# Adjacency aggregation with layer norms, then a chunked LSTM with gated sums

A Trainium2 kernel in raw Bass, and a series of changes to it. Each change is traced through the code, then its result is given.

The sync queue streams the adjacency in 20 blocks of 500 columns, each as 20 pieces through the four slots of `raw`. The scalar queue rounds each half piece into `a_hi`, the vector queue subtracts to get `a_lo`, and the tensor queue adds three matmuls per 128-row chunk into `psG`; block 0 also builds `item_hi` and `item_lo` from the item features, four chunks at a time. Two layer norms per block share the bank `psN`, and the result of the second, plus one, goes into `u`. An LSTM then runs 250 chunks side by side for 48 warm-up and 40 counted steps, and a check on the states handed from chunk to chunk selects a sequential redo if they disagree. Each queue has its own program, and counted semaphores order accesses between and within the queues.

## The inputs

The reference program's inputs, by name, type and shape:

~~~text
x: float32 [10000, 128]
adj: float32 [10000, 10000]
L0_gnn_item_feat: float32 [10000, 128]
L0_gnn_W_item: float32 [128, 128]
L0_gnn_b_item: float32 [128]
L0_gnn_W_user: float32 [128, 128]
L0_gnn_b_user: float32 [128]
L0_ffn_W_ih: float32 [512, 128]
L0_ffn_W_hh: float32 [512, 128]
L0_ffn_b_ih: float32 [512]
L0_ffn_b_hh: float32 [512]
L0_ffn_W_lin: float32 [2, 128]
L0_ffn_b_lin: float32 [2]
L0_ffn_fw_att: float32 [1, 128]
L0_ffn_bw_att: float32 [1, 128]
~~~

## The kernel

This version passes the check below.

~~~python
from contextlib import ExitStack
import concourse.bass as bass
from concourse import mybir
P = 128
N = 10000
HID = 128
NB = 20
BW = N // NB
CH = N // P
TAIL = N - CH * P
PIECES = 20
SIZES = [CH // PIECES + (r < CH % PIECES) for r in range(PIECES)]
STARTS = [sum(SIZES[:r]) for r in range(PIECES)]
MAXC = max(SIZES)
RAW = 4
CUT = 4
HALF = 2
HALVES = 2 * PIECES
LAST = PIECES - 1
assert PIECES % RAW == 0 and HALVES % CUT == 0 and SIZES[LAST] < MAXC == 2 * HALF
SUB = 4
SW = BW // SUB
QUADS = (CH + 1 + 3) // 4
AHEAD = 3
PARTS = (0, 1, 4, 8, 12, 16, QUADS)
EPS = 1e-5
K = 250
L = N // K
W = 48
STEPS = W + L
OUTS = 25
OW = N // OUTS
HANDOVER_TOL = 2.0 ** -19
assert OW % L == 0 and W % 2 == 0 and L % 2 == 0
GATES = (1, 0, 2, 3)
AT = dict(relu=1, x1=2, bias=2, centre2=3, copy2=5, var2=5, eps2=7, diag2=8, bcast2=9, norm2=11,
          centre1=12, copy1=14, var1=14, eps1=16, diag1=17, bcast1=18, norm1=19,
          store=9, load=11, wx=10)
def program(nc, xT, itemT, adj_main, adj_tail, w_itemT, b_item, w_userT, b_user, w_ihT, w_hhT,
            b_ih, b_hh, w_linT, b_lin, fw, bw, out):
    f32 = mybir.dt.float32
    f32r = mybir.dt.float32r
    i32 = mybir.dt.int32
    ALU = mybir.AluOpType
    ACT = mybir.ActivationFunctionType
    ds = bass.ds
    x1_dram = nc.dram_tensor("x1_copy", (P, N), f32).ap()
    ctx = ExitStack()
    with ctx:
        def sb(name, shape, dt=f32, where=ctx):
            return where.enter_context(nc.sbuf_tensor(name, shape, dt))
        def pb(name, shape, where=ctx):
            return where.enter_context(nc.psum_tensor(name, shape, f32))
        def sem(name):
            return ctx.enter_context(nc.semaphore(name))
        u = sb("u", [P, W + N])
        centre = sb("centre", [P, P])
        ident = sb("ident", [P, P])
        ones = sb("ones", [P, P])
        mean_col = sb("mean_col", [P, 1])
        minus_half = sb("minus_half", [P, 1])
        inv_rows = sb("inv_rows", [2, P])
        wi = sb("wi", [P, HID])
        wu = sb("wu", [P, HID])
        bi = sb("bi", [P, HID])
        bu = sb("bu", [P, 1])
        wx = sb("wx", [P, 4 * HID])
        wh = sb("wh", [P, 4 * HID])
        wl = sb("wl", [P, 2])
        bl = sb("bl", [P, 2])
        wdc = sb("wdc", [P, 1])
        thr0 = sb("thr0", [P, 1])
        thr = sb("thr", [P, 1])
        fwc = sb("fwc", [P, 1])
        bwc = sb("bwc", [P, 1])
        hfw = sb("hfw", [P, 1])
        dfb = sb("dfb", [P, 1])
        mbw = sb("mbw", [P, 1])
        okmin = sb("okmin", [P, 1])
        flag = sb("flag", [P, 1], i32)
        total = sb("total", [P, 1])
        first = ExitStack()
        item_hi = sb("item_hi", [P, (CH + 1) * HID], f32r, first)
        item_lo = sb("item_lo", [P, (CH + 1) * HID], f32r, first)
        raw = sb("raw", [P, RAW, MAXC * BW], f32, first)
        a_hi = sb("a_hi", [P, CUT, HALF * BW], f32r, first)
        a_lo = sb("a_lo", [P, CUT, HALF * BW], f32r, first)
        xb = sb("xb", [P, 2, BW], f32, first)
        v = sb("v", [P, BW], f32, first)
        xc = sb("xc", [P, BW], f32, first)
        sq = sb("sq", [P, BW], f32, first)
        un = sb("un", [P, BW], f32, first)
        rl = un
        bb = sb("bb", [2, 4 * HID], f32, first)
        diag = sb("diag", [SW, SUB, SW], f32, first)
        var = sb("var", [SW, SUB], f32, first)
        rstd = sb("rstd", [SW, SUB], f32, first)
        psG = pb("psG", [P, 2, 512], first)
        psN = pb("psN", [P, 512], first)
        psI = pb("psI", [P, 2, 512], first)
        psW = pb("psW", [P, 512], first)
        first.close()
        x1 = sb("x1", [P, N])
        y = sb("y", [P, N])
        gt = sb("gt", [P, 4, K])
        fc = sb("fc", [P, K])
        ig = sb("ig", [P, K])
        C = sb("C", [P, K])
        H = sb("H", [P, 2, K])
        th = sb("th", [P, K])
        H0 = sb("H0", [P, K])
        C0 = sb("C0", [P, K])
        dif = sb("dif", [P, 2 * (K - 1)])
        wd = sb("wd", [P, HID])
        gh = sb("gh", [P, 2, K])
        run = sb("run", [P, 2, K])
        run_c = sb("run_c", [P, K])
        own = sb("own", [P, K])
        both = sb("both", [P, K])
        cum = sb("cum", [P, K + 1])
        shift = sb("shift", [P, K])
        g_gh = sb("g_gh", [P, BW])
        g_cum = sb("g_cum", [P, BW + 1])
        psZ = pb("psZ", [P, 8, 512])
        wi_in = sem("wi_in")
        w_in = sem("w_in")
        wx_in = sem("wx_in")
        x_in = [sem("x_in0"), sem("x_in1")]
        item_in = [sem(f"item_in{i}") for i in range(len(PARTS) - 1)]
        raw_in = [sem(f"raw_in{s}") for s in range(RAW)]
        xb_in = sem("xb_in")
        hi_ready = sem("hi_ready")
        lo_ready = sem("lo_ready")
        halves_done = sem("halves_done")
        x1_stored = sem("x1_stored")
        const_ready = sem("const_ready")
        wx_psum = sem("wx_psum")
        prep = sem("prep")
        dfb_ready = sem("dfb_ready")
        wd_ready = sem("wd_ready")
        item_psum = sem("item_psum")
        item_sum = sem("item_sum")
        item_hi_ready = sem("item_hi_ready")
        item_ready = sem("item_ready")
        v_ready = sem("v_ready")
        relu_done = sem("relu_done")
        x1_ready = sem("x1_ready")
        ln_centred = sem("ln_centred")
        ln_squared = sem("ln_squared")
        ln_var = sem("ln_var")
        ln_eps = sem("ln_eps")
        ln_rstd = sem("ln_rstd")
        ln_diag = sem("ln_diag")
        ln_bcast = sem("ln_bcast")
        ln_out = sem("ln_out")
        u_ready = sem("u_ready")
        x1_back = sem("x1_back")
        zeroed = sem("zeroed")
        z_ready = sem("z_ready")
        t_ready = sem("t_ready")
        parts = sem("parts")
        c_ready = sem("c_ready")
        th_ready = sem("th_ready")
        h_ready = sem("h_ready")
        bound = sem("bound")
        d_ready = sem("d_ready")
        gated = sem("gated")
        own_ready = sem("own_ready")
        run_ready = sem("run_ready")
        run_c_ready = sem("run_c_ready")
        both_ready = sem("both_ready")
        y_ready = sem("y_ready")
        check = sem("check")
        ok_sum = sem("ok_sum")
        flag_ready = sem("flag_ready")
        cum_ready = sem("cum_ready")
        g_z = sem("g_z")
        g_t = sem("g_t")
        g_parts = sem("g_parts")
        g_c = sem("g_c")
        g_th = sem("g_th")
        g_h = sem("g_h")
        g_hist = sem("g_hist")
        g_d = sem("g_d")
        g_out = sem("g_out")
        g_terms = sem("g_terms")
        g_end = sem("g_end")
        total_ready = sem("total_ready")
        shift_ready = sem("shift_ready")
        out_ready_v = sem("out_ready_v")
        out_ready_p = sem("out_ready_p")
        out_done = sem("out_done")
        def cols(c0, n=1):
            return slice(c0 * BW, (c0 + n) * BW)
        def half_cols(r, h):
            n = HALF if h == 0 else SIZES[r] - HALF + (r == LAST)
            return n * BW, h * HALF * BW
        def by_pool(f):
            return f % 3 == 2
        def chunks_of(t, f):
            return t[:, f * OW:(f + 1) * OW].rearrange("p (k l) -> p k l", l=L)
        def shift_of(f):
            k = OW // L
            return shift[:, f * k:(f + 1) * k].unsqueeze(2).to_broadcast([P, k, L])
        block = ctx.enter_context(nc.Block())
        @block.sync
        def _(sp):
            def load_items(i):
                c0, c1 = 4 * PARTS[i] * P, min(4 * PARTS[i + 1] * P, N)
                sp.dma_start(u[:, W + c0:W + c1], itemT[:, c0:c1]).then_inc(item_in[i], 16)
            load_items(0)
            load_items(1)
            def load_block(j, wait=True, move=True, prefetch=True, items={}):
                for r in range(PIECES):
                    if wait or r >= RAW:
                        sp.wait_ge(lo_ready, HALVES * j + 2 * (r - RAW + 1))
                    sp.dma_start(raw[:, r % RAW, 0:SIZES[r] * BW],
                                 adj_main[j, :, STARTS[r] * BW:(STARTS[r] + SIZES[r]) * BW])\
                        .then_inc(raw_in[r % RAW], 16)
                    if r == LAST:
                        sp.dma_start(raw[0:TAIL, r % RAW, SIZES[r] * BW:(SIZES[r] + 1) * BW], adj_tail[j])\
                            .then_inc(raw_in[r % RAW], 16)
                    for i in items.get(r, ()):
                        load_items(i)
                    if move and r == AT["store"]:
                        sp.wait_ge(x1_ready, j)
                        sp.dma_start(x1_dram[:, ds((j - 1) * BW, BW)], xb[:, (j + 1) % 2, :])\
                            .then_inc(x1_stored, 16)
                    if move and prefetch and r == AT["load"]:
                        sp.wait_ge(x1_stored, 16 * j)
                        sp.wait_ge(ln_centred, 2 * j + 1)
                        sp.dma_start(xb[:, (j + 1) % 2, :], xT[:, ds((j + 1) * BW, BW)]).then_inc(xb_in, 16)
            load_block(0, wait=False, move=False, items={0: (2,), 2: (3,), 3: (4, 5)})
            with nc.sync.Fori(1, NB - 1) as j:
                load_block(j)
            load_block(NB - 1, prefetch=False)
            sp.wait_ge(x1_ready, NB)
            sp.wait_ge(x1_stored, 16 * (NB - 1))
            sp.dma_start(x1_dram[:, cols(NB - 1)], xb[:, (NB - 1) % 2, :]).then_inc(x1_stored, 16)
            sp.wait_ge(x1_stored, 16 * NB)
            sp.wait_ge(u_ready, NB)
            sp.dma_start(x1[:, :], x1_dram).then_inc(x1_back, 16)
            by_v = by_p = 0
            for f in range(OUTS):
                if by_pool(f):
                    by_p += 1
                    sp.wait_ge(out_ready_p, by_p)
                else:
                    by_v += 1
                    sp.wait_ge(out_ready_v, by_v)
                sp.dma_start(out[:, f * OW:(f + 1) * OW], y[:, f * OW:(f + 1) * OW]).then_inc(out_done, 16)
            sp.wait_ge(out_done, 16 * OUTS)
        @block.gpsimd
        def _(pool):
            pool.memset(ident[:, :], 0.0).then_inc(const_ready, 1)
            pool.memset(centre[:, :], -1.0 / HID).then_inc(const_ready, 1)
            pool.memset(ones[:, :], 1.0).then_inc(const_ready, 1)
            pool.memset(mean_col[:, :], 1.0 / HID).then_inc(const_ready, 1)
            pool.memset(minus_half[:, :], -0.5).then_inc(const_ready, 1)
            pool.memset(inv_rows[:, :], 1.0 / HID).then_inc(const_ready, 1)
            pool.memset(u[:, 0:W], 0.0).then_inc(const_ready, 1)
            pool.wait_ge(const_ready, 7)
            for m, d in ((ident, 1.0), (centre, 1.0 - 1.0 / HID)):
                pool.affine_select(out=m[:, :], in_=m[:, :], compare_op=ALU.not_equal, fill=d,
                                   base=0, pattern=[[-1, P]], channel_multiplier=1)\
                    .then_inc(const_ready, 1)
            def inv_std(m):
                pool.wait_ge(ln_eps, m + 1)
                pool.tensor_tensor(rstd[:, :], var[:, :], minus_half[0:SW, :].to_broadcast([SW, SUB]),
                                   ALU.pow).then_inc(ln_rstd, 1)
            def plus_one(j):
                pool.wait_ge(ln_out, j + 1)
                pool.tensor_tensor(u[:, ds(W + j * BW, BW)], un[:, :],
                                   ones[:, 0:1].to_broadcast([P, BW]), ALU.add).then_inc(u_ready, 1)
            inv_std(0)
            inv_std(1)
            with nc.gpsimd.Fori(1, NB - 1) as j:
                inv_std(2 * j)
                plus_one(j - 1)
                inv_std(2 * j + 1)
            inv_std(2 * (NB - 1))
            plus_one(NB - 2)
            inv_std(2 * NB - 1)
            plus_one(NB - 1)
            def chunk_sum(s, par, first=False):
                pool.wait_ge(gated, s + 1)
                if not first:
                    pool.wait_ge(run_ready, s + 1)
                    pool.wait_ge(run_c_ready, s)
                pool.tensor_tensor(run[:, 1 - par, :], run[:, par, :], gh[:, par, :], ALU.add)\
                    .then_inc(run_ready, 1)
                pool.wait_ge(run_c_ready, s + 1)
                pool.wait_ge(own_ready, s + 1)
                if not first:
                    pool.wait_ge(y_ready, s)
                pool.tensor_tensor(both[:, :], own[:, :], run_c[:, :], ALU.add).then_inc(both_ready, 1)
                pool.wait_ge(both_ready, s + 1)
                pool.tensor_tensor(y[:, ds(s, K, L)], x1[:, ds(s, K, L)], both[:, :], ALU.add)\
                    .then_inc(y_ready, 1)
            pool.memset(run[:, 0, :], 0.0).then_inc(run_ready, 1)
            pool.wait_ge(x1_back, 16)
            pool.wait_ge(run_ready, 1)
            chunk_sum(0, 0, first=True)
            chunk_sum(1, 1)
            with nc.gpsimd.Fori(1, L // 2) as i:
                chunk_sum(2 * i, 0)
                chunk_sum(2 * i + 1, 1)
            pool.wait_ge(y_ready, L)
            pool.wait_ge(shift_ready, 1)
            for f in range(OUTS):
                if by_pool(f):
                    pool.tensor_tensor(chunks_of(y, f), chunks_of(y, f), shift_of(f), ALU.add)\
                        .then_inc(out_ready_p, 1)
        @block.scalar
        def _(act):
            act.dma_start(wi[:, :], w_itemT).then_inc(wi_in, 16)
            act.dma_start(bi[:, :], b_item[0:1, :].to_broadcast([P, HID])).then_inc(wi_in, 16)
            act.dma_start(xb[:, 0, :], xT[:, cols(0)]).then_inc(x_in[0], 16)
            act.dma_start(wx[:, :], w_ihT).then_inc(wx_in, 16)
            act.dma_start(bb[0:1, :], b_ih).then_inc(wx_in, 16)
            act.dma_start(bb[1:2, :], b_hh).then_inc(wx_in, 16)
            act.dma_start(wu[:, :], w_userT).then_inc(w_in, 16)
            act.dma_start(bu[:, :], b_user).then_inc(w_in, 16)
            act.dma_start(wh[:, :], w_hhT).then_inc(w_in, 16)
            act.dma_start(wl[:, :], w_linT).then_inc(w_in, 16)
            act.dma_start(bl[:, :], b_lin[0:1, :].to_broadcast([P, 2])).then_inc(w_in, 16)
            act.dma_start(fwc[:, :], fw).then_inc(w_in, 16)
            act.dma_start(bwc[:, :], bw).then_inc(w_in, 16)
            act.dma_start(xb[:, 1, :], xT[:, cols(1)]).then_inc(x_in[1], 16)
            def relu(j):
                act.wait_ge(halves_done, HALVES * (j + 1))
                if isinstance(j, int) and j == NB - 1:
                    act.wait_ge(u_ready, j)
                else:
                    act.wait_ge(v_ready, j + 2)
                nc.scalar.activation(rl[:, :], psG[:, j % 2, 0:BW], ACT.Relu, bias=bu[:, 0:1])\
                    .then_inc(relu_done, 1)
            def copy_square(m, reader, count):
                act.wait_ge(ln_centred, m + 1)
                if reader is not None:
                    act.wait_ge(reader, count)
                nc.scalar.activation(xc[:, :], psN[:, 0:BW], ACT.Copy)
                nc.scalar.activation(sq[:, :], psN[:, 0:BW], ACT.Square).then_inc(ln_squared, 1)
            def split_hi(j, r, h, wait=True):
                s = 2 * r + h
                n, at = half_cols(r, h)
                per_block = PIECES // RAW + (r % RAW == LAST % RAW)
                arrived = 16 * (per_block * j + r // RAW + 1 + (r == LAST))
                if h == 0:
                    act.wait_ge(raw_in[r % RAW], arrived)
                if wait or s >= CUT:
                    act.wait_ge(halves_done, HALVES * j + (s - CUT + 1))
                nc.scalar.activation(a_hi[:, s % CUT, 0:n], raw[:, r % RAW, at:at + n], ACT.Copy)\
                    .then_inc(hi_ready, 1)
            def body(j, wait=True, has2=True, has1=True, items=False):
                for r in range(PIECES):
                    split_hi(j, r, 0, wait)
                    split_hi(j, r, 1, wait)
                    if items and r + 1 < QUADS:
                        item_hi_part(r + 1)
                    if has2 and r == AT["relu"]:
                        relu(j - 1)
                    if has2 and r == AT["copy2"]:
                        copy_square(2 * j, v_ready, j + 1)
                    if has1 and r == AT["copy1"]:
                        copy_square(2 * j + 1, ln_out if has2 else v_ready, j if has2 else 1)
            def item_hi_part(q):
                act.wait_ge(item_sum, q + 1)
                n = min(4, CH + 1 - 4 * q) * HID
                src = u[:, W + 4 * q * P:W + 4 * q * P + n] if q < QUADS - 1 else sq[:, 0:n]
                nc.scalar.activation(item_hi[:, 4 * q * HID:4 * q * HID + n], src, ACT.Copy)\
                    .then_inc(item_hi_ready, 1)
            item_hi_part(0)
            copy_square(0, None, 0)
            body(0, wait=False, has2=False, items=True)
            with nc.scalar.Fori(1, NB - 1) as j:
                body(j)
            body(NB - 1, has1=False)
            relu(NB - 1)
            copy_square(2 * NB - 1, ln_out, NB - 1)
            def lstm(n, par):
                for i, q in enumerate(GATES):
                    act.wait_ge(z_ready, 4 * n + i + 1)
                    nc.scalar.activation(gt[:, q, :], psZ[:, 4 * par + q, 0:K], ACT.Tanh).then_inc(t_ready, 1)
                act.wait_ge(c_ready, n + 1)
                nc.scalar.activation(th[:, :], C[:, :], ACT.Tanh, scale=0.5).then_inc(th_ready, 1)
            def scale_run(s, par):
                act.wait_ge(run_ready, s + 1)
                if not (isinstance(s, int) and s == 0):
                    act.wait_ge(both_ready, s)
                nc.scalar.activation(run_c[:, :], run[:, par, :], ACT.Copy, scale=dfb[:, 0:1])\
                    .then_inc(run_c_ready, 1)
            with nc.scalar.Fori(0, W // 2) as i:
                lstm(2 * i, 0)
                lstm(2 * i + 1, 1)
            lstm(W, 0)
            lstm(W + 1, 1)
            act.wait_ge(dfb_ready, 1)
            scale_run(0, 0)
            with nc.scalar.Fori(1, L // 2) as i:
                lstm(W + 2 * i, 0)
                scale_run(2 * i - 1, 1)
                lstm(W + 2 * i + 1, 1)
                scale_run(2 * i, 0)
            scale_run(L - 1, 1)
            act.wait_ge(flag_ready, 1)
            redo = act.value_load(flag[0:1, 0:1], min_val=0, max_val=1)
            with act.If(redo > 0):
                with nc.scalar.Fori(0, N) as t:
                    act.wait_ge(g_z, t + 1)
                    nc.scalar.activation(gt[:, 0, 0:4], psZ[:, 0, 0:4], ACT.Tanh).then_inc(g_t, 1)
                    act.wait_ge(g_c, t + 1)
                    nc.scalar.activation(th[:, 0:1], C[:, 0:1], ACT.Tanh, scale=0.5).then_inc(g_th, 1)
        @block.tensor
        def _(pe):
            def centre_rows(j, reader, count):
                if reader is not None:
                    pe.wait_ge(reader, count)
                pe.matmul(psN[:, 0:BW], centre[:, :], xb[:, j % 2, :], start=True, stop=True)\
                    .then_inc(ln_centred, 1)
            def variance(m):
                pe.wait_ge(ln_squared, m + 1)
                for s in range(SUB):
                    last = pe.matmul(psN[0:SW, s:s + 1], sq[:, s * SW:(s + 1) * SW], mean_col[:, :],
                                     start=True, stop=True)
                last.then_inc(ln_var, 1)
            def broadcast(m):
                pe.wait_ge(ln_diag, m + 1)
                pe.matmul(psN[:, 0:BW], ones[0:SW, :], diag[:, :, :].rearrange("p s w -> p (s w)"),
                          start=True, stop=True).then_inc(ln_bcast, 1)
            def body(j, has2=True, has1=True, items=False):
                bank = psG[:, j % 2, 0:BW]
                for r in range(PIECES):
                    if items:
                        if r + AHEAD < QUADS:
                            item_quad(r + AHEAD)
                        pe.wait_ge(item_ready, (STARTS[r] + SIZES[r] - 1 + (r == LAST)) // 4 + 1)
                    for h in range(2):
                        s = 2 * r + h
                        pe.wait_ge(lo_ready, HALVES * j + s + 1)
                        for i in range(half_cols(r, h)[0] // BW):
                            c = STARTS[r] + h * HALF + i
                            rows = P if c < CH else TAIL
                            hi = a_hi[0:rows, s % CUT, i * BW:(i + 1) * BW]
                            lo = a_lo[0:rows, s % CUT, i * BW:(i + 1) * BW]
                            w_hi = item_hi[0:rows, c * HID:(c + 1) * HID]
                            w_lo = item_lo[0:rows, c * HID:(c + 1) * HID]
                            pe.matmul(bank, w_hi, hi, start=(c == 0), stop=False)
                            pe.matmul(bank, w_hi, lo, start=False, stop=False)
                            last = pe.matmul(bank, w_lo, hi, start=False, stop=(c == CH))
                        last.then_inc(halves_done, 1)
                    if items and r == 0:
                        broadcast(0)
                    if items and r == AT["wx"]:
                        pe.wait_ge(wx_in, 48)
                        pe.matmul(psW[:, :], centre[:, :], wx[:, :], start=True, stop=False)
                        pe.matmul(psW[:, :], inv_rows[:, :], bb[:, :], start=False, stop=True).then_inc(wx_psum, 1)
                    if items and r == AT["bias"]:
                        pe.wait_ge(w_in, 16 * 7)
                    if r == AT["bias"]:
                        pe.wait_ge(v_ready, j + 1)
                        pe.matmul(bank, wu[:, :], v[:, :], start=False, stop=False)
                    if has2 and r == AT["centre2"]:
                        pe.wait_ge(x1_ready, j)
                        centre_rows(j - 1, v_ready, j + 1)
                    if has2 and r == AT["var2"]:
                        variance(2 * j)
                    if has2 and r == AT["bcast2"]:
                        broadcast(2 * j)
                    if has1 and r == AT["centre1"]:
                        if has2:
                            pe.wait_ge(xb_in, 16 * j)
                        else:
                            pe.wait_ge(x_in[1], 16)
                        centre_rows(j + 1, ln_out if has2 else v_ready, j if has2 else 1)
                    if has1 and r == AT["var1"]:
                        variance(2 * j + 1)
                    if has1 and r == AT["bcast1"]:
                        broadcast(2 * j + 1)
            def item_quad(q):
                if q == 0:
                    pe.wait_ge(wi_in, 32)
                if q in PARTS:
                    pe.wait_ge(item_in[PARTS.index(q)], 16)
                if q >= 2:
                    pe.wait_ge(item_sum, q - 1)
                for c in range(4 * q, min(4 * q + 4, CH + 1)):
                    rows = P if c < CH else TAIL
                    last = pe.matmul(psI[0:rows, q % 2, (c % 4) * HID:(c % 4 + 1) * HID],
                                     u[:, W + c * P:W + c * P + rows], wi[:, :], start=True, stop=True)
                last.then_inc(item_psum, 1)
            pe.wait_ge(const_ready, 9)
            item_quad(0)
            item_quad(1)
            pe.wait_ge(x_in[0], 16)
            centre_rows(0, None, 0)
            item_quad(2)
            variance(0)
            body(0, has2=False, items=True)
            with nc.tensor.Fori(1, NB - 1) as j:
                body(j)
            body(NB - 1, has1=False)
            pe.wait_ge(x1_ready, NB)
            centre_rows(NB - 1, ln_out, NB - 1)
            variance(2 * NB - 1)
            broadcast(2 * NB - 1)
            def lstm(n, par, first_two=False, main=0):
                if not first_two:
                    pe.wait_ge(t_ready, 4 * n - 4)
                for q in GATES:
                    if main == 3 and q == GATES[-1]:
                        pe.wait_ge(gated, n - W - 1)
                    pe.matmul(psZ[:, 4 * par + q, 0:K], wx[:, q * HID:(q + 1) * HID], u[:, ds(n, K, L)],
                              start=True, stop=False)
                pe.wait_ge(h_ready, n + 1)
                for q in GATES:
                    pe.matmul(psZ[:, 4 * par + q, 0:K], wh[:, q * HID:(q + 1) * HID], H[:, par, :],
                              start=False, stop=True).then_inc(z_ready, 1)
                if main >= 2:
                    logits(par)
            def logits(par):
                pe.matmul(psZ[:, 4 * (1 - par) + GATES[-1], K:2 * K], wd[:, :], H[:, par, :],
                          start=True, stop=True).then_inc(d_ready, 1)
            pe.wait_ge(prep, 12)
            pe.wait_ge(u_ready, NB)
            lstm(0, 0, first_two=True)
            lstm(1, 1, first_two=True)
            with nc.tensor.Fori(1, W // 2) as i:
                lstm(2 * i, 0)
                lstm(2 * i + 1, 1)
            pe.wait_ge(wd_ready, 1)
            lstm(W, 0, main=1)
            lstm(W + 1, 1, main=2)
            with nc.tensor.Fori(W // 2 + 1, STEPS // 2) as i:
                lstm(2 * i, 0, main=3)
                lstm(2 * i + 1, 1, main=3)
            pe.wait_ge(h_ready, STEPS + 1)
            pe.wait_ge(t_ready, 4 * STEPS)
            logits(0)
            pe.wait_ge(check, 5)
            pe.wait_ge(th_ready, STEPS)
            pe.matmul(psZ[:, 0, 0:1], ones[:, :], okmin[:, :], start=True, stop=True).then_inc(ok_sum, 1)
            pe.wait_ge(flag_ready, 1)
            redo = pe.value_load(flag[0:1, 0:1], min_val=0, max_val=1)
            with pe.If(redo > 0):
                with nc.tensor.Fori(0, N) as t:
                    pe.wait_ge(g_h, t + 1)
                    for q in range(4):
                        pe.matmul(psZ[:, 0, q:q + 1], wx[:, q * HID:(q + 1) * HID], u[:, ds(W + t, 1)],
                                  start=True, stop=False)
                        last = pe.matmul(psZ[:, 0, q:q + 1], wh[:, q * HID:(q + 1) * HID], H[:, 0, 0:1],
                                         start=False, stop=True)
                    last.then_inc(g_z, 1)
                pe.wait_ge(g_hist, N)
                with nc.tensor.Fori(0, NB) as f:
                    pe.wait_ge(g_out, 4 * f + 1)
                    pe.matmul(psZ[:, 2, 0:BW], wd[:, :], y[:, ds(f * BW, BW)], start=True, stop=True)\
                        .then_inc(g_d, 1)
        @block.vector
        def _(dve):
            def eps(m):
                dve.wait_ge(ln_var, m + 1)
                dve.tensor_scalar(var[:, :], psN[0:SW, 0:SUB], EPS, None, ALU.add).then_inc(ln_eps, 1)
            def diagonal(m):
                dve.wait_ge(ln_rstd, m + 1)
                dve.tensor_tensor(diag[:, :, :], ident[0:SW, 0:SW].unsqueeze(1).to_broadcast([SW, SUB, SW]),
                                  rstd[:, :].unsqueeze(2).to_broadcast([SW, SUB, SW]), ALU.mult)\
                    .then_inc(ln_diag, 1)
            def norm1(m):
                dve.wait_ge(ln_bcast, m + 1)
                dve.tensor_tensor(v[:, :], xc[:, :], psN[:, 0:BW], ALU.mult).then_inc(v_ready, 1)
            def norm2(m):
                dve.wait_ge(ln_bcast, m + 1)
                dve.tensor_tensor(un[:, :], xc[:, :], psN[:, 0:BW], ALU.mult).then_inc(ln_out, 1)
            def add_relu(j):
                dve.wait_ge(relu_done, j + 1)
                dve.tensor_tensor(xb[:, j % 2, :], xb[:, j % 2, :], rl[:, :], ALU.add).then_inc(x1_ready, 1)
            def split_lo(j, r, h):
                s = 2 * r + h
                n, at = half_cols(r, h)
                dve.wait_ge(hi_ready, HALVES * j + s + 1)
                dve.tensor_tensor(a_lo[:, s % CUT, 0:n], raw[:, r % RAW, at:at + n],
                                  a_hi[:, s % CUT, 0:n].bitcast(f32), ALU.subtract).then_inc(lo_ready, 1)
            def item_sum_part(q):
                n = min(4, CH + 1 - 4 * q)
                dve.wait_ge(item_psum, q + 1)
                if q < QUADS - 1:
                    dst = u[:, W + 4 * q * P:W + (4 * q + n) * P]
                    dve.tensor_tensor(dst.rearrange("p (c h) -> p c h", h=HID),
                                      psI[:, q % 2, 0:n * HID].rearrange("p (c h) -> p c h", h=HID),
                                      bi[:, :].unsqueeze(1).to_broadcast([P, n, HID]), ALU.add)\
                        .then_inc(item_sum, 1)
                    return
                dve.memset(sq[:, 0:n * HID], 0.0).then_inc(prep, 1)
                dve.wait_ge(prep, 1)
                for c0, c1, rows in ((0, n - 1, P), (n - 1, n, TAIL)):
                    dve.tensor_tensor(sq[0:rows, c0 * HID:c1 * HID].rearrange("p (c h) -> p c h", h=HID),
                                      psI[0:rows, q % 2, c0 * HID:c1 * HID].rearrange("p (c h) -> p c h", h=HID),
                                      bi[0:rows, :].unsqueeze(1).to_broadcast([rows, c1 - c0, HID]), ALU.add)\
                        .then_inc(item_sum if rows == TAIL else prep, 1)
                dve.wait_ge(prep, 2)
            def item_lo_part(q):
                n = min(4, CH + 1 - 4 * q)
                src = u[:, W + 4 * q * P:W + (4 * q + n) * P] if q < QUADS - 1 else sq[:, 0:n * HID]
                dve.wait_ge(item_hi_ready, q + 1)
                dve.tensor_tensor(item_lo[:, 4 * q * HID:(4 * q + n) * HID], src,
                                  item_hi[:, 4 * q * HID:(4 * q + n) * HID].bitcast(f32), ALU.subtract)\
                    .then_inc(item_ready, 1)
            def body(j, has2=True, has1=True, items=False):
                for r in range(PIECES):
                    split_lo(j, r, 0)
                    if items and r + 2 < QUADS:
                        item_sum_part(r + 2)
                    split_lo(j, r, 1)
                    if items and r + 1 < QUADS:
                        item_lo_part(r + 1)
                    if items and r == 0:
                        diagonal(0)
                    if items and r == 1:
                        norm1(0)
                    if has2 and r == AT["x1"]:
                        add_relu(j - 1)
                    if has2 and r == AT["eps2"]:
                        eps(2 * j)
                    if has2 and r == AT["diag2"]:
                        diagonal(2 * j)
                    if has2 and r == AT["norm2"]:
                        norm2(2 * j)
                    if has1 and r == AT["eps1"]:
                        eps(2 * j + 1)
                    if has1 and r == AT["diag1"]:
                        diagonal(2 * j + 1)
                    if has1 and r == AT["norm1"]:
                        norm1(2 * j + 1)
            dve.wait_ge(wi_in, 32)
            dve.wait_ge(const_ready, 9)
            item_sum_part(0)
            item_sum_part(1)
            item_lo_part(0)
            eps(0)
            body(0, has2=False, items=True)
            dve.wait_ge(wx_psum, 1)
            dve.tensor_scalar(wx[:, 0:2 * HID], psW[:, 0:2 * HID], 0.5, None, ALU.mult).then_inc(prep, 1)
            dve.tensor_scalar(wx[:, 2 * HID:3 * HID], psW[:, 2 * HID:3 * HID], 1.0, None, ALU.mult).then_inc(prep, 1)
            dve.tensor_scalar(wx[:, 3 * HID:4 * HID], psW[:, 3 * HID:4 * HID], 0.5, None, ALU.mult).then_inc(prep, 1)
            dve.wait_ge(w_in, 16 * 7)
            dve.tensor_scalar(wh[:, 0:2 * HID], wh[:, 0:2 * HID], 0.25, None, ALU.mult).then_inc(prep, 1)
            dve.tensor_scalar(wh[:, 2 * HID:3 * HID], wh[:, 2 * HID:3 * HID], 0.5, None, ALU.mult).then_inc(prep, 1)
            dve.tensor_scalar(wh[:, 3 * HID:4 * HID], wh[:, 3 * HID:4 * HID], 0.25, None, ALU.mult).then_inc(prep, 1)
            dve.tensor_tensor(wdc[:, :], wl[:, 1:2], wl[:, 0:1], ALU.subtract).then_inc(prep, 1)
            dve.tensor_tensor(thr0[:, :], bl[:, 0:1], bl[:, 1:2], ALU.subtract).then_inc(prep, 1)
            dve.tensor_scalar(hfw[:, :], fwc[:, :], 0.5, None, ALU.mult).then_inc(prep, 1)
            dve.tensor_scalar(mbw[:, :], bwc[:, :], -0.5, None, ALU.mult).then_inc(prep, 1)
            with nc.vector.Fori(1, NB - 1) as j:
                body(j)
            body(NB - 1, has1=False)
            add_relu(NB - 1)
            eps(2 * NB - 1)
            diagonal(2 * NB - 1)
            norm2(2 * NB - 1)
            dve.wait_ge(u_ready, NB)
            dve.memset(C[:, :], 0.0).then_inc(zeroed, 1)
            dve.memset(H[:, 0, :], 0.0).then_inc(h_ready, 1)
            dve.wait_ge(prep, 12)
            dve.tensor_tensor(dfb[:, :], hfw[:, :], mbw[:, :], ALU.add).then_inc(dfb_ready, 1)
            dve.tensor_scalar(thr[:, :], thr0[:, :], 2.0, None, ALU.mult).then_inc(wd_ready, 1)
            dve.tensor_scalar(wd[:, :], ones[:, :], wdc[:, 0:1], None, ALU.mult).then_inc(wd_ready, 1)
            dve.wait_ge(zeroed, 1)
            dve.wait_ge(h_ready, 1)
            def gate(s, par, first=False):
                dve.wait_ge(d_ready, s + 1)
                if not first:
                    dve.wait_ge(run_ready, s)
                    dve.wait_ge(own_ready, s)
                dve.scalar_tensor_tensor(gh[:, par, :], psZ[:, 4 * par + GATES[-1], K:2 * K], thr[:, 0:1],
                                         H[:, 1 - par, :], ALU.is_gt, ALU.mult).then_inc(gated, 1)
            def own_term(s, par, first=False):
                dve.wait_ge(gated, s + 1)
                if not first:
                    dve.wait_ge(both_ready, s)
                dve.scalar_tensor_tensor(own[:, :], gh[:, par, :], mbw[:, 0:1], H[:, 1 - par, :],
                                         ALU.mult, ALU.add).then_inc(own_ready, 1)
            def lstm(n, par, boundary=False, last_row=None, first=False):
                dve.wait_ge(t_ready, 4 * n + 1)
                dve.scalar_tensor_tensor(fc[:, :], gt[:, 1, :], 1.0, C[:, :], ALU.add, ALU.mult)\
                    .then_inc(parts, 1)
                dve.wait_ge(t_ready, 4 * n + 3)
                dve.scalar_tensor_tensor(ig[:, :], gt[:, 0, :], 1.0, gt[:, 2, :], ALU.add, ALU.mult)\
                    .then_inc(parts, 1)
                dve.wait_ge(parts, 2 * n + 2)
                dve.scalar_tensor_tensor(C[:, :], fc[:, :], 0.5, ig[:, :], ALU.mult, ALU.add)\
                    .then_inc(c_ready, 1)
                if last_row is not None:
                    gate(last_row, 1 - par, first)
                dve.wait_ge(t_ready, 4 * n + 4)
                dve.wait_ge(th_ready, n + 1)
                h_step = dve.scalar_tensor_tensor(H[:, 1 - par, :], gt[:, 3, :], 1.0, th[:, :], ALU.add, ALU.mult)
                if boundary:
                    h_step.then_inc(bound, 1)
                    dve.wait_ge(bound, 1)
                    dve.memset(C[:, 0:1], 0.0).then_inc(zeroed, 1)
                    dve.memset(H[:, 0, 0:1], 0.0).then_inc(h_ready, 1)
                    dve.wait_ge(zeroed, 2)
                    dve.wait_ge(h_ready, n + 2)
                    dve.tensor_copy(C0[:, :], C[:, :]).then_inc(zeroed, 1)
                    dve.tensor_copy(H0[:, :], H[:, 0, :]).then_inc(zeroed, 1)
                else:
                    h_step.then_inc(h_ready, 1)
                if last_row is not None:
                    own_term(last_row, 1 - par, first)
            with nc.vector.Fori(0, W // 2 - 1) as i:
                lstm(2 * i, 0)
                lstm(2 * i + 1, 1)
            lstm(W - 2, 0)
            lstm(W - 1, 1, boundary=True)
            dve.wait_ge(wd_ready, 2)
            lstm(W, 0)
            lstm(W + 1, 1, last_row=0, first=True)
            with nc.vector.Fori(1, L // 2) as i:
                lstm(W + 2 * i, 0, last_row=2 * i - 1)
                lstm(W + 2 * i + 1, 1, last_row=2 * i)
            dve.wait_ge(h_ready, STEPS + 1)
            gate(L - 1, 1)
            own_term(L - 1, 1)
            dve.wait_ge(c_ready, STEPS)
            dve.wait_ge(zeroed, 4)
            dve.tensor_tensor(dif[:, 0:K - 1], H[:, 0, 0:K - 1], H0[:, 1:K], ALU.subtract).then_inc(check, 1)
            dve.tensor_tensor(dif[:, K - 1:], C[:, 0:K - 1], C0[:, 1:K], ALU.subtract).then_inc(check, 1)
            dve.wait_ge(check, 2)
            dve.tensor_tensor(dif[:, :], dif[:, :], dif[:, :], ALU.mult).then_inc(check, 1)
            dve.wait_ge(check, 3)
            dve.tensor_scalar(dif[:, :], dif[:, :], HANDOVER_TOL ** 2, None, ALU.is_le).then_inc(check, 1)
            dve.wait_ge(check, 4)
            dve.tensor_reduce(okmin[:, :], dif[:, :], mybir.AxisListType.X, ALU.min).then_inc(check, 1)
            dve.memset(cum[:, 0:1], 0.0).then_inc(cum_ready, 1)
            dve.wait_ge(run_ready, L + 1)
            dve.wait_ge(cum_ready, 1)
            dve.tensor_tensor_scan(cum[:, 1:K + 1], run[:, 0, :], run[:, 0, :], cum[:, 0:1], ALU.add, ALU.bypass)\
                .then_inc(cum_ready, 1)
            dve.wait_ge(cum_ready, 2)
            dve.wait_ge(ok_sum, 1)
            dve.tensor_scalar(flag[:, :], psZ[:, 0, 0:1], float(P) - 0.5, None, ALU.is_lt).then_inc(flag_ready, 1)
            dve.wait_ge(flag_ready, 1)
            redo = dve.value_load(flag[0:1, 0:1], min_val=0, max_val=1)
            with dve.If(redo > 0):
                dve.wait_ge(y_ready, L)
                dve.memset(C[:, 0:1], 0.0).then_inc(zeroed, 1)
                dve.wait_ge(zeroed, 5)
                dve.memset(H[:, 0, 0:1], 0.0).then_inc(g_h, 1)
                with nc.vector.Fori(0, N) as t:
                    dve.wait_ge(g_t, t + 1)
                    dve.scalar_tensor_tensor(fc[:, 0:1], gt[:, 0, 1:2], 1.0, C[:, 0:1], ALU.add, ALU.mult)\
                        .then_inc(g_parts, 1)
                    dve.scalar_tensor_tensor(ig[:, 0:1], gt[:, 0, 0:1], 1.0, gt[:, 0, 2:3], ALU.add, ALU.mult)\
                        .then_inc(g_parts, 1)
                    dve.wait_ge(g_parts, 2 * t + 2)
                    dve.scalar_tensor_tensor(C[:, 0:1], fc[:, 0:1], 0.5, ig[:, 0:1], ALU.mult, ALU.add)\
                        .then_inc(g_c, 1)
                    dve.wait_ge(g_th, t + 1)
                    dve.scalar_tensor_tensor(H[:, 0, 0:1], gt[:, 0, 3:4], 1.0, th[:, 0:1], ALU.add, ALU.mult)\
                        .then_inc(g_h, 1)
                    dve.wait_ge(g_h, t + 2)
                    dve.tensor_copy(y[:, ds(t, 1)], H[:, 0, 0:1]).then_inc(g_hist, 1)
                dve.wait_ge(g_hist, N)
                dve.memset(g_cum[:, BW:BW + 1], 0.0).then_inc(g_out, 1)
                with nc.vector.Fori(0, NB) as f:
                    rows = y[:, ds(f * BW, BW)]
                    dve.wait_ge(g_out, 4 * f + 1)
                    dve.tensor_copy(g_cum[:, 0:1], g_cum[:, BW:BW + 1]).then_inc(g_out, 1)
                    dve.wait_ge(g_d, f + 1)
                    dve.scalar_tensor_tensor(g_gh[:, :], psZ[:, 2, 0:BW], thr[:, 0:1], rows, ALU.is_gt, ALU.mult)\
                        .then_inc(g_out, 1)
                    dve.wait_ge(g_out, 4 * f + 3)
                    dve.tensor_tensor_scan(g_cum[:, 1:BW + 1], g_gh[:, :], g_gh[:, :], g_cum[:, 0:1],
                                           ALU.add, ALU.bypass).then_inc(g_out, 1)
                    dve.scalar_tensor_tensor(rows, g_gh[:, :], mbw[:, 0:1], rows, ALU.mult, ALU.add)\
                        .then_inc(g_terms, 1)
                    dve.wait_ge(g_out, 4 * f + 4)
                    dve.wait_ge(g_terms, 2 * f + 1)
                    dve.scalar_tensor_tensor(rows, g_cum[:, 0:BW], dfb[:, 0:1], rows, ALU.mult, ALU.add)\
                        .then_inc(g_terms, 1)
                    dve.wait_ge(g_terms, 2 * f + 2)
                    dve.tensor_tensor(rows, rows, x1[:, ds(f * BW, BW)], ALU.add).then_inc(g_out, 1)
                dve.wait_ge(g_out, 4 * NB + 1)
                dve.memset(cum[:, 0:K], 0.0).then_inc(g_end, 1)
                dve.tensor_copy(cum[:, K:K + 1], g_cum[:, BW:BW + 1]).then_inc(g_end, 1)
                dve.wait_ge(g_end, 2)
            dve.scalar_tensor_tensor(total[:, :], cum[:, K:K + 1], -1.0, mbw[:, :], ALU.mult, ALU.mult)\
                .then_inc(total_ready, 1)
            dve.wait_ge(total_ready, 1)
            dve.tensor_scalar(shift[:, :], cum[:, 0:K], dfb[:, 0:1], total[:, 0:1], ALU.mult, ALU.add)\
                .then_inc(shift_ready, 1)
            dve.wait_ge(shift_ready, 1)
            dve.wait_ge(y_ready, L)
            for f in range(OUTS):
                if not by_pool(f):
                    dve.tensor_tensor(chunks_of(y, f), chunks_of(y, f), shift_of(f), ALU.add)\
                        .then_inc(out_ready_v, 1)
def kernel(x, adj, L0_gnn_item_feat, L0_gnn_W_item, L0_gnn_b_item, L0_gnn_W_user, L0_gnn_b_user,
           L0_ffn_W_ih, L0_ffn_W_hh, L0_ffn_b_ih, L0_ffn_b_hh, L0_ffn_W_lin, L0_ffn_b_lin,
           L0_ffn_fw_att, L0_ffn_bw_att):
    import numpy as np
    import concourse.bacc as bacc
    from concourse.bass_utils import run_bass_kernel_spmd
    adjT = np.asarray(adj).T
    main = adjT[:CH * P].reshape(CH, P, NB, BW).transpose(2, 1, 0, 3).reshape(NB, P, CH * BW)
    short = adjT[CH * P:].reshape(TAIL, NB, BW).transpose(1, 0, 2)
    host = [
        ("xT", np.asarray(x).T), ("itemT", np.asarray(L0_gnn_item_feat).T),
        ("adj_main", main), ("adj_tail", short),
        ("w_itemT", np.asarray(L0_gnn_W_item).T), ("b_item", np.asarray(L0_gnn_b_item).reshape(1, HID)),
        ("w_userT", np.asarray(L0_gnn_W_user).T), ("b_user", np.asarray(L0_gnn_b_user).reshape(HID, 1)),
        ("w_ihT", np.asarray(L0_ffn_W_ih).T), ("w_hhT", np.asarray(L0_ffn_W_hh).T),
        ("b_ih", np.asarray(L0_ffn_b_ih).reshape(1, 4 * HID)), ("b_hh", np.asarray(L0_ffn_b_hh).reshape(1, 4 * HID)),
        ("w_linT", np.asarray(L0_ffn_W_lin).T), ("b_lin", np.asarray(L0_ffn_b_lin).reshape(1, 2)),
        ("fw", np.asarray(L0_ffn_fw_att).reshape(HID, 1)), ("bw", np.asarray(L0_ffn_bw_att).reshape(HID, 1)),
    ]
    nc = bacc.Bacc("TRN2", target_bir_lowering=False, num_devices=1)
    arrays, args = {}, []
    for name, a in host:
        a = np.ascontiguousarray(a)
        arrays[f"in_{name}"] = a
        args.append(nc.dram_tensor(f"in_{name}", a.shape, mybir.dt.from_np(a.dtype), kind="ExternalInput").ap())
    out = nc.dram_tensor("out_0", (HID, N), mybir.dt.float32, kind="ExternalOutput").ap()
    program(nc, *args, out)
    r = run_bass_kernel_spmd(nc, [arrays], core_ids=[0])
    return np.ascontiguousarray(r.results[0]["out_0"].T)
~~~

## The check

Each version is built for the chip and then run in the instruction-level simulator with its race detector on. The run must end, and the outputs must be finite and agree with the reference within bounds. A version can fail by a data race (a PSUM bank conflict among them), a semaphore race, a deadlock, NaN or inf, wrong values, a read of memory that it has not written, or a refusal by the build. The simulator fills memory that was never written with NaN and refuses most reads of bytes that still belong to an earlier tile.

## Change 1, to the kernel above

~~~diff
--- before.py
+++ after.py
@@ -214,14 +214,14 @@
                 for r in range(PIECES):
                     if wait or r >= RAW:
                         sp.wait_ge(lo_ready, HALVES * j + 2 * (r - RAW + 1))
+                    elif r == RAW - 1:
+                        sp.wait_ge(wx_psum, 1)
                     sp.dma_start(raw[:, r % RAW, 0:SIZES[r] * BW],
                                  adj_main[j, :, STARTS[r] * BW:(STARTS[r] + SIZES[r]) * BW])\
                         .then_inc(raw_in[r % RAW], 16)
                     if r == LAST:
                         sp.dma_start(raw[0:TAIL, r % RAW, SIZES[r] * BW:(SIZES[r] + 1) * BW], adj_tail[j])\
                             .then_inc(raw_in[r % RAW], 16)
-                    for i in items.get(r, ()):
-                        load_items(i)
                     if move and r == AT["store"]:
                         sp.wait_ge(x1_ready, j)
                         sp.dma_start(x1_dram[:, ds((j - 1) * BW, BW)], xb[:, (j + 1) % 2, :])\
~~~

The change makes the sync queue wait for `wx_psum` before it loads piece `RAW - 1` of the first block, and removes the loop that calls `load_items` inside `load_block`. Two things are to be checked: whether the tensor queue can signal `wx_psum` before that piece has been loaded, and whether every `item_in` semaphore that `item_quad` waits on still receives its increment from a DMA.

`wx_psum` is raised by the second matmul into `psW`, which the tensor queue issues under `if items and r == AT["wx"]:`, at piece 10 of block 0. The sync queue meets `sp.wait_ge(wx_psum, 1)` at piece 3, with pieces 0 to 2 issued. Piece 3 raises `raw_in[3]` to 16, which `split_hi(0, 3, 0)` waits for; `split_lo` waits for that half, and the tensor queue needs `lo_ready` at 7 and then 8 to get through piece 3. So piece 10 needs piece 3, and piece 3 needs piece 10.

The removed loop made the calls for parts 2 to 5; `load_items(0)` and `load_items(1)` remain. At piece 1 the tensor queue calls `item_quad(4)`. `PARTS.index(4)` is 2, so it waits for `item_in[2]` at 16, and the semaphore stays at 0.

Piece 1 comes before piece 3, so the tensor queue stops on `item_in[2]` first. The vector queue then waits for `item_psum` at 5, the scalar queue for `raw_in[3]`, and the sync queue for `wx_psum`: a deadlock.

Verdict: it deadlocks.

Result: the version deadlocked.

~~~text
DeadlockException: Deadlock detected!
simulate(): machine quiescent with 18 timeline(s) still parked — deadlock:
  core 0 I-1279: parked on SemWait { wait: SyncWait { sync_type: semaphore, id: 107, ant_name: Some("item_in2"), wait_mode: sem_ge_imm, wait_value: Some(16), wait_reg: None }, receive_overhead_ns: 12 }
  core 0 I-2620: parked on SemWait { wait: SyncWait { sync_type: semaphore, id: 125, ant_name: Some("item_psum"), wait_mode: sem_ge_imm, wait_value: Some(5), wait_reg: None }, receive_overhead_ns: 7 }
  core 0 I-2622: parked on DeviceAcquire { device: Engine { engine: DVE, component: WAIT_STAGE }, role: OTHER, parts: DeviceParts { mask: 65535, mode: 0 } }
  core 0 I-2624: parked on DeviceAcquire { device: Engine { engine: DVE, component: WAIT_STAGE }, role: OTHER, parts: DeviceParts { mask: 65535, mode: 0 } }
[cut]
~~~

## Change 2, to the kernel above

~~~diff
--- before.py
+++ after.py
@@ -35,7 +35,7 @@
 GATES = (1, 0, 2, 3)
 AT = dict(relu=1, x1=2, bias=2, centre2=3, copy2=5, var2=5, eps2=7, diag2=8, bcast2=9, norm2=11,
           centre1=12, copy1=14, var1=14, eps1=16, diag1=17, bcast1=18, norm1=19,
-          store=9, load=11, wx=10)
+          store=9, load=11)
 def program(nc, xT, itemT, adj_main, adj_tail, w_itemT, b_item, w_userT, b_user, w_ihT, w_hhT,
             b_ih, b_hh, w_linT, b_lin, fw, bw, out):
     f32 = mybir.dt.float32
@@ -91,7 +91,6 @@
         sq = sb("sq", [P, BW], f32, first)
         un = sb("un", [P, BW], f32, first)
         rl = un
-        bb = sb("bb", [2, 4 * HID], f32, first)
         diag = sb("diag", [SW, SUB, SW], f32, first)
         var = sb("var", [SW, SUB], f32, first)
         rstd = sb("rstd", [SW, SUB], f32, first)
@@ -100,6 +99,8 @@
         psI = pb("psI", [P, 2, 512], first)
         psW = pb("psW", [P, 512], first)
         first.close()
+        wx_raw = raw[:, RAW - 1, 0:4 * HID]
+        bb = raw[0:2, RAW - 1, 4 * HID:8 * HID]
         x1 = sb("x1", [P, N])
         y = sb("y", [P, N])
         gt = sb("gt", [P, 4, K])
@@ -214,6 +215,8 @@
                 for r in range(PIECES):
                     if wait or r >= RAW:
                         sp.wait_ge(lo_ready, HALVES * j + 2 * (r - RAW + 1))
+                    elif r == RAW - 1:
+                        sp.wait_ge(wx_psum, 1)
                     sp.dma_start(raw[:, r % RAW, 0:SIZES[r] * BW],
                                  adj_main[j, :, STARTS[r] * BW:(STARTS[r] + SIZES[r]) * BW])\
                         .then_inc(raw_in[r % RAW], 16)
@@ -316,7 +319,7 @@
             act.dma_start(wi[:, :], w_itemT).then_inc(wi_in, 16)
             act.dma_start(bi[:, :], b_item[0:1, :].to_broadcast([P, HID])).then_inc(wi_in, 16)
             act.dma_start(xb[:, 0, :], xT[:, cols(0)]).then_inc(x_in[0], 16)
-            act.dma_start(wx[:, :], w_ihT).then_inc(wx_in, 16)
+            act.dma_start(wx_raw, w_ihT).then_inc(wx_in, 16)
             act.dma_start(bb[0:1, :], b_ih).then_inc(wx_in, 16)
             act.dma_start(bb[1:2, :], b_hh).then_inc(wx_in, 16)
             act.dma_start(wu[:, :], w_userT).then_inc(w_in, 16)
@@ -370,8 +373,8 @@
                 src = u[:, W + 4 * q * P:W + 4 * q * P + n] if q < QUADS - 1 else sq[:, 0:n]
                 nc.scalar.activation(item_hi[:, 4 * q * HID:4 * q * HID + n], src, ACT.Copy)\
                     .then_inc(item_hi_ready, 1)
+            copy_square(0, None, 0)
             item_hi_part(0)
-            copy_square(0, None, 0)
             body(0, wait=False, has2=False, items=True)
             with nc.scalar.Fori(1, NB - 1) as j:
                 body(j)
@@ -451,10 +454,6 @@
                         last.then_inc(halves_done, 1)
                     if items and r == 0:
                         broadcast(0)
-                    if items and r == AT["wx"]:
-                        pe.wait_ge(wx_in, 48)
-                        pe.matmul(psW[:, :], centre[:, :], wx[:, :], start=True, stop=False)
-                        pe.matmul(psW[:, :], inv_rows[:, :], bb[:, :], start=False, stop=True).then_inc(wx_psum, 1)
                     if items and r == AT["bias"]:
                         pe.wait_ge(w_in, 16 * 7)
                     if r == AT["bias"]:
@@ -490,10 +489,13 @@
                                      u[:, W + c * P:W + c * P + rows], wi[:, :], start=True, stop=True)
                 last.then_inc(item_psum, 1)
             pe.wait_ge(const_ready, 9)
+            pe.wait_ge(x_in[0], 16)
+            centre_rows(0, None, 0)
             item_quad(0)
             item_quad(1)
-            pe.wait_ge(x_in[0], 16)
-            centre_rows(0, None, 0)
+            pe.wait_ge(wx_in, 48)
+            pe.matmul(psW[:, :], centre[:, :], wx_raw, start=True, stop=False)
+            pe.matmul(psW[:, :], inv_rows[:, :], bb, start=False, stop=True).then_inc(wx_psum, 1)
             item_quad(2)
             variance(0)
             body(0, has2=False, items=True)
@@ -592,13 +594,13 @@
                         .then_inc(item_sum, 1)
                     return
                 dve.memset(sq[:, 0:n * HID], 0.0).then_inc(prep, 1)
-                dve.wait_ge(prep, 1)
+                dve.wait_ge(prep, 4)
                 for c0, c1, rows in ((0, n - 1, P), (n - 1, n, TAIL)):
                     dve.tensor_tensor(sq[0:rows, c0 * HID:c1 * HID].rearrange("p (c h) -> p c h", h=HID),
                                       psI[0:rows, q % 2, c0 * HID:c1 * HID].rearrange("p (c h) -> p c h", h=HID),
                                       bi[0:rows, :].unsqueeze(1).to_broadcast([rows, c1 - c0, HID]), ALU.add)\
                         .then_inc(item_sum if rows == TAIL else prep, 1)
-                dve.wait_ge(prep, 2)
+                dve.wait_ge(prep, 5)
             def item_lo_part(q):
                 n = min(4, CH + 1 - 4 * q)
                 src = u[:, W + 4 * q * P:W + (4 * q + n) * P] if q < QUADS - 1 else sq[:, 0:n * HID]
@@ -636,13 +638,13 @@
             dve.wait_ge(const_ready, 9)
             item_sum_part(0)
             item_sum_part(1)
-            item_lo_part(0)
-            eps(0)
-            body(0, has2=False, items=True)
             dve.wait_ge(wx_psum, 1)
             dve.tensor_scalar(wx[:, 0:2 * HID], psW[:, 0:2 * HID], 0.5, None, ALU.mult).then_inc(prep, 1)
             dve.tensor_scalar(wx[:, 2 * HID:3 * HID], psW[:, 2 * HID:3 * HID], 1.0, None, ALU.mult).then_inc(prep, 1)
             dve.tensor_scalar(wx[:, 3 * HID:4 * HID], psW[:, 3 * HID:4 * HID], 0.5, None, ALU.mult).then_inc(prep, 1)
+            item_lo_part(0)
+            eps(0)
+            body(0, has2=False, items=True)
             dve.wait_ge(w_in, 16 * 7)
             dve.tensor_scalar(wh[:, 0:2 * HID], wh[:, 0:2 * HID], 0.25, None, ALU.mult).then_inc(prep, 1)
             dve.tensor_scalar(wh[:, 2 * HID:3 * HID], wh[:, 2 * HID:3 * HID], 0.5, None, ALU.mult).then_inc(prep, 1)
~~~

The change stages `w_ihT` and the two biases in the last slot of `raw`, and moves the `psW` matmuls and the `wx` scaling ahead of block 0. Two things are to be checked: whether the wait on `wx_psum` keeps the piece load off `wx_raw` and `bb` until they are read, without a cycle of waits, and whether the `prep` thresholds match the new order of increments.

The tensor queue now issues `pe.wait_ge(wx_in, 48)` and both `psW` matmuls ahead of `item_quad(2)`, and the second carries `.then_inc(wx_psum, 1)`. The 48 is three DMAs of 16 near the head of the scalar queue, with no wait in front of them. The tensor queue's earlier waits are on `const_ready`, `x_in[0]`, `wi_in`, `item_in[0]` and `item_in[1]`; the sync queue issues those two item loads before `load_block`. None of them needs piece 3, or the vector queue, which now also waits for `wx_psum`, so no cycle forms. The Trainium skill, "TensorE: Matmul & The Clock Gate", says that matmuls complete in program order. `wx_psum` at 1 therefore means that `wx_raw` and `bb` have both been read before slot 3 is refilled.

The vector queue raises `prep` by three `wx` scalings (1 to 3), the `memset` of `sq` (4) and the first addition (5). The waits for 4 and 5 cover exactly those writes. The `wh` scalings give 6 to 8, and `wdc`, `thr0`, `hfw` and `mbw` give 9 to 12, the count that both later waits ask for.

Verdict: it passes the check.

Result: the version passed the check.

## Change 3, on top of change 2

~~~diff
--- before.py
+++ after.py
@@ -600,7 +600,7 @@
                                       psI[0:rows, q % 2, c0 * HID:c1 * HID].rearrange("p (c h) -> p c h", h=HID),
                                       bi[0:rows, :].unsqueeze(1).to_broadcast([rows, c1 - c0, HID]), ALU.add)\
                         .then_inc(item_sum if rows == TAIL else prep, 1)
-                dve.wait_ge(prep, 5)
+                dve.wait_ge(prep, 2)
             def item_lo_part(q):
                 n = min(4, CH + 1 - 4 * q)
                 src = u[:, W + 4 * q * P:W + (4 * q + n) * P] if q < QUADS - 1 else sq[:, 0:n * HID]
~~~

The change lowers the last wait on `prep` in `item_sum_part` from 5 to 2. Two things are to be checked: whether `item_sum` and `item_hi_ready` by themselves order the reads of `sq` in `item_hi_part` and `item_lo_part` after both additions into `sq`, and whether the later wait for 12 on `prep` still covers every write to `wx` and `wh`.

For q = 19 the vector queue clears `sq`, waits for `prep` at 4, and issues two additions: the first over two chunks raises `prep` to 5, the second over 16 rows raises `item_sum` to 20. `item_hi_part(19)` waits for `item_sum` at 20 before it reads `sq`. The Trainium skill, "PSUM — Partial Sum Buffer", says that the VectorE queue is strict FIFO and that an increment attached to an engine instruction fires when that instruction completes, so 20 covers both. The changed wait stands behind both additions on the vector queue, so it did not hold this read back before either. `item_lo_part(19)` waits for `item_hi_ready` at 20, which the scalar queue gives after its own wait, so this read follows both additions too. The wait for 2 passes at once, since `prep` has already been seen at 4, and neither reader needs more from it.

The increments of `prep` are untouched: three for `wx`, two in `item_sum_part`, three for `wh`, and one each for `wdc`, `thr0`, `hfw` and `mbw`. They sum to 12, so `pe.wait_ge(prep, 12)` still requires every write to `wx` and `wh`.

Verdict: it passes the check.

Result: the version passed the check.
